# A change to a kernel

A Trainium2 kernel in raw Bass for eight cores. Each change is traced through the code before it is run; then its result is given, and at the end why.

## The inputs

The reference program's inputs, by name, type and shape, before any split over the cores:

~~~text
L0_attn_x: float32 [8, 4096, 1024]
L0_attn_W: float32 [1024, 1024]
L0_attn_b: float32 [1024]
L0_ffn_w1: float32 [4096, 1024]
L0_ffn_b1: float32 [4096]
L0_ffn_w2: float32 [1024, 4096]
L0_ffn_b2: float32 [1024]
L1_attn_Wk: float32 [1024, 1024]
L1_attn_Wv: float32 [1024, 1024]
L1_attn_Wo: float32 [1024, 1024]
L1_attn_freqs: float32 [1024]
L1_ffn_W_in: float32 [2040, 1024]
L1_ffn_b_in: float32 [2040]
L1_ffn_W_out: float32 [1024, 2040]
~~~

## The kernel

This version passes the check below. Parts that the changes do not touch are left out, as marked.

~~~python
import contextlib
import math
import numpy as np
import ml_dtypes
import concourse.bass as bass
import concourse.mybir as mybir
from concourse.bass_utils import run_bass_kernel_spmd
F32 = mybir.dt.float32
BF16 = mybir.dt.bfloat16
I32 = mybir.dt.int32
F8 = mybir.dt.float8e4
AF = mybir.ActivationFunctionType
ALU = mybir.AluOpType
AX = mybir.AxisListType
D = 1024
T = 4096
NKT = 8
NTT = 32
NCH = 8
TREE_DEPTH = 7
TREE_PAR = 8
N_NODES = 255
N_INNER = 127
NTILE = 2 * TREE_PAR
# ... lines 25 to 66 left out
def host_prep(inp):
    f32 = np.float32
    cont = np.ascontiguousarray
    c = {}
# ... lines 71 to 77 stand in the diff
    c["WvT"] = cont(inp["L1_attn_Wv"].astype(f32).T)
    c["WoT"] = cont(inp["L1_attn_Wo"].astype(f32).T)
    c["fr_col"] = cont(inp["L1_attn_freqs"].astype(f32).reshape(8, 128).T)
# ... lines 81 to 99 left out
    per_core = [{"x": cont(inp["L0_attn_x"].astype(f32)[i])} for i in range(8)]
# ... lines 101 to 107 stand in the diff
    "bin_col": ([128, NTILE], F32), "WoutT": ([NTILE * 128, 1024], F32),
    "identf": ([128, 128], F32), "ident": ([128, 128], BF16), "band": ([128, 146], F32),
    "eps_col": ([128, 1], F32),
# ... lines 111 to 113 left out
class Ctx:
# ... lines 115 to 138 stand in the diff
    turned = [(t, True) for t in range(s + 1, NCH)]
    plain = [(t, False) for t in range(s + 1)]
    out = []
    while turned or plain:
        if len(turned) >= len(plain):
            out.append(turned.pop(0))
        else:
            out.append(plain.pop(0))
    return out
FILL = [_fill_order(s) for s in range(NCH)]
def _n_turned(s):
# ... lines 150 to 156 stand in the diff
    def at(name, cols, dtype, off):
        return nc.alloc_sbuf_tensor_at("at_" + name, [128, cols], dtype, offset=base + off)
# ... lines 159 to 162 left out
    xn = at("xn", 2 * D, BF16, 160 * K)
# ... lines 164 to 169 left out
    warm = at("warm", 1, F32, 198 * K + 3872)
    rm = at("rm", 32 * 9, F32, 198 * K)
    nm = at("nm", 32, F32, 198 * K + 1152)
    identf = at("identf", 128, F32, 198 * K + 1280)
    onesf = at("onesf", 128, F32, 198 * K + 1792)
    ident = at("ident", 128, BF16, 198 * K + 2304)
# ... lines 176 to 181 left out
    bcol = at("bcol", 8, F32, 198 * K + 3200)
# ... lines 183 to 189 stand in the diff
    xr = at("xr", 2 * D, F32, 88 * K)
    b2bc = at("b2bc", D, F32, 172 * K)
    zp = at("zp", 1024, F32, 188 * K)
    def sem(name):
        return es.enter_context(nc.semaphore("at_" + name))
    es_ps = contextlib.ExitStack()
# ... lines 196 to 204 left out
    ld_c, ld_id, ld_b2 = sem("ld_c"), sem("ld_id"), sem("ld_b2")
    ld_w = [sem("ld_w%d" % g) for g in range(4)]
    ld_x = [sem("ld_x%d" % b) for b in range(4)]
    st_xT = sem("st_xT")
    st_e = [sem("st_e%d" % b) for b in range(4)]
    ld_e = [sem("ld_e%d" % b) for b in range(3)]
    ld_r = [sem("ld_r%d" % b) for b in range(2)]
    st_o = [sem("st_o%d" % b) for b in range(2)]
    pe_tx, pe_f, pe_tf, pe_e, pe_ct = sem("pe_tx"), sem("pe_f"), sem("pe_tf"), sem("pe_e"), sem("pe_ct")
    pe_mr, pe_t, pe_z, pe_c = sem("pe_mr"), sem("pe_t"), sem("pe_z"), sem("pe_c")
    act_sq, act_fe, act_tf = sem("act_sq"), sem("act_fe"), sem("act_tf")
    act_mr, act_x = sem("act_mr"), sem("act_x")
    dve_st, dve_ag, dve_rs, dve_n, dve_tx = sem("dve_st"), sem("dve_ag"), sem("dve_rs"), sem("dve_n"), sem("dve_tx")
    dve_mx, dve_cm, dve_ct, dve_nm, dve_dg = sem("dve_mx"), sem("dve_cm"), sem("dve_ct"), sem("dve_nm"), sem("dve_dg")
# ... lines 219 to 228 stand in the diff
        return (c0, c1 - c0, c0 - lo) if c1 > c0 else None
# ... lines 230 to 238 left out
    def sync_prog(sync):
# ... lines 240 to 256 left out
        for s in range(NCH):
            for pos, (t, turned) in enumerate(FILL[s]):
                g = 8 * s + pos
                a, b = min(s, t), max(s, t)
                for h in range(2):
                    n = 2 * _sb(a, b) + h
                    sync.wait_ge(st_e[n % 4], 16 * (n // 4 + 1))
                if g < 3:
                    sync.wait_ge(pe_e, 4 * _sb(g, 7) + 4)
# ... lines 266 to 272 stand in the diff
        gpsimd.memset(rm[:], -3.0e38).then_inc(gp_0, 1)
# ... lines 274 to 313 left out
        for q in range(NCH):
            for a in range(q + 1):
                for h in range(2):
# ... lines 317 to 319 left out
                    for m, (r, (c0, w, b0)) in enumerate(todo):
                        o = (n % 4) * 1024 + (r % 2) * 512 + c0
                        ins = gpsimd.tensor_add(out=est[:, o:o + w], in0=est[:, o:o + w], in1=band[:, b0:b0 + w])
                        if m == len(todo) - 1:
                            ins.then_inc(gp_band, 1)
                            n_b += 1
# ... lines 326 to 331 stand in the diff
                                total(0, pos)
# ... lines 333 to 336 left out
        def load_r(i):
            gpsimd.dma_start(out=xr[:, (i % 2) * D:(i % 2 + 1) * D], in_=x_dram[i * 128:(i + 1) * 128, :]).then_inc(ld_r[i % 2], 16)
        def add_b2(i):
            gpsimd.wait_ge(ld_r[i % 2], 16 * (i // 2 + 1))
            r = xr[:, (i % 2) * D:(i % 2 + 1) * D]
            gpsimd.tensor_add(out=r, in0=r, in1=b2bc[:]).then_inc(gp_b, 1)
        def row(i):
            gpsimd.wait_ge(dve_o, i + 1)
            gpsimd.dma_start(out=x1p_dram[i * 128:(i + 1) * 128, :],
                             in_=xr[:, (i % 2) * D:(i % 2 + 1) * D]).then_inc(st_o[i % 2], 16)
# ... lines 347 to 359 stand in the diff
            for r in range(4):
                order.append((8 * (r + 1) + 0.5, 1, r))
                if r:
                    order.append((8 * r + 4.5, 2, r))
# ... lines 364 to 377 stand in the diff
            tensor.wait_ge(dve_n, i + 1)
# ... lines 379 to 514 left out
    def act_prog(scalar):
        def root(pair):
            scalar.wait_ge(dve_ag, 2 * pair + 2)
            if pair >= 2:
                scalar.wait_ge(dve_rs, pair - 1)
            b = pair % 2
            v = st[:, b * 32:(b + 1) * 32].rearrange("p (i c) -> p i c", i=2)[:, :, 13]
            scalar.activation(out=sd[:, 2 * b:2 * b + 2], in_=v, func=AF.Sqrt, bias=epsc[:, 0:1]).then_inc(act_sq, 1)
# ... lines 523 to 534 left out
        def keep_m(s):
            scalar.wait_ge(pe_mr, s + 1)
# ... lines 537 to 542 stand in the diff
            if turned:
                ri = _n_turned(s) + sum(FILL[s][p][1] for p in range(pos))
                scalar.wait_ge(ld_e[g % 3], 16 * (g // 3 + 1))
                scalar.wait_ge(dve_nm, s + 1)
                if ri >= 2:
                    scalar.wait_ge(pe_t, 2 * ri - 2)
                else:
                    scalar.wait_ge(pe_f, 8 * NCH)
                    scalar.wait_ge(st_xT, 16 * NCH)
# ... lines 552 to 575 left out
        for q in range(NCH):
# ... lines 577 to 583 left out
            for a in range(q + 1):
                for r in range(4):
                    n = 4 * a + r
# ... lines 587 to 592 stand in the diff
                        for pos in range(8):
# ... lines 594 to 600 left out
    def dve_prog(vector):
# ... lines 602 to 613 left out
        def normalize(pair):
            b = pair % 2
            vector.wait_ge(act_sq, pair + 1)
            vector.reciprocal(out=rs[:, 2 * b:2 * b + 2], in_=sd[:, 2 * b:2 * b + 2]).then_inc(dve_rs, 1)
            for w in range(2):
                i = 2 * pair + w
                if i >= 4:
                    vector.wait_ge(pe_tx, i - 3)
                vector.wait_ge(dve_rs, pair + 1)
                vector.wait_ge(dve_ag, 2 * pair + 2)
                vector.tensor_scalar(out=xn_of(i), in0=xt[:, (i % 4) * D:(i % 4 + 1) * D],
                                     scalar1=st[:, b * 32 + w * 16 + 12:b * 32 + w * 16 + 13],
                                     scalar2=rs[:, 2 * b + w:2 * b + w + 1],
                                     op0=ALU.subtract, op1=ALU.mult).then_inc(dve_n, 1)
# ... lines 628 to 701 left out
        def inverse(s):
            vector.wait_ge(pe_z, s + 1)
            z = zt[:, (s % 2) * 4:(s % 2 + 1) * 4]
            if s < NCH - 1:
# ... lines 706 to 713 left out
                vector.reciprocal(out=inv[:, (s % 2) * 4:(s % 2 + 1) * 4], in_=z).then_inc(dve_inv, 1)
            else:
                vector.reciprocal(out=inv[:, (s % 2) * 4:(s % 2 + 1) * 4], in_=ptf[1][:, 0:4]).then_inc(dve_inv, 1)
        def rows(i):
            s, r = i // 4, i % 4
            vector.wait_ge(pe_c, i + 1)
            vector.wait_ge(gp_b, i + 1)
            vector.wait_ge(dve_inv, s + 1)
# ... lines 722 to 727 stand in the diff
            else:
                less(s, pos)
        vector.memset(epsc[:], LN_EPS).then_inc(dve_0, 1)
# ... lines 731 to 764 left out
        for s in range(NCH):
# ... lines 766 to 768 left out
            order = [(7.0, 2, 0)]
            for pos in range(8):
# ... lines 771 to 778 stand in the diff
                elif s + 1 < NCH:
# ... lines 780 to 788 stand in the diff
    K = 1024
# ... lines 790 to 814 stand in the diff
                                    ("cprod", 8, F32, 4), ("halfpi", 1, F32, 4), ("small", 40, F32, 4),
                                    ("smalli", 8, I32, 4)):
        at(name, cols, dtype, off)
        off += (cols * size + 31) // 32 * 32
    assert base + off <= nc.sbuf_usable_end - 32
    sems = {}
    for name in ("ld_const", "ld_iota", "ld_wv", "ld_wo", "ld_wout", "ld_win0", "ld_win1", "ld_win2", "ld_win3", "ld_xn0", "ld_xn1",
# ... lines 822 to 828 stand in the diff
    fg, fg_sem = ctx.fg, ctx.fg_sem
    fg_wv, fg_win, fg_wout, fg_wo, fg_xn = fg["wv"], fg["win"], fg["wout"], fg["wo"], fg["xn"]
    cosu, sinu, ang, turn_, turni, iota = fg["cosu"], fg["sinu"], fg["ang"], fg["turn"], fg["turni"], fg["iota"]
    freq, halfpi, rot, small, smalli, fg_ones = fg["freq"], fg["halfpi"], fg["rot"], fg["small"], fg["smalli"], fg["ones"]
    fg_const, fg_iota, fg_t, fg_act, fg_chain = (fg_sem["ld_const"], fg_sem["ld_iota"], fg_sem["dve_t"], fg_sem["act_t"],
                                                 fg_sem["dve_chain"])
# ... lines 835 to 866 stand in the diff
    st_x = [sem("st_x%d" % b) for b in range(4)]
# ... lines 868 to 874 stand in the diff
    xn1_out = xn1_dram.rearrange("p (k t) -> p k t", k=NKT)
    def sync_prog(sync):
        d = ctx.t
        def load_xc(q):
# ... lines 879 to 896 stand in the diff
                sync.wait_ge(dve_t, j + 1)
# ... lines 898 to 902 left out
            if i < NTT:
                if i == 1:
                    sync.dma_start(out=freq[:], in_=d["d_fr_col"]).then_inc(fg_const, 16)
                    sync.dma_start(out=halfpi[:], in_=d["d_halfpi"]).then_inc(fg_const, 16)
# ... lines 907 to 917 stand in the diff
                sync.wait_ge(dve_x, i + 1)
                sync.dma_start(out=x1_dram[i * 128:(i + 1) * 128, :], in_=xo[:, (i % 4) * D:(i % 4 + 1) * D]).then_inc(st_x[i % 4], 16)
                if i == 4 * (NCH - 1):
                    sync.wait_ge(pe_h, NTT * NCH)
                    load_xn1(1)
# ... lines 923 to 939 stand in the diff
# ... lines 940 to 943 left out
        gpsimd.wait_ge(pe_h, NTT * NCH)
        gpsimd.dma_start(out=fg_wout[:].rearrange("p (k n) -> p k n", k=NTILE),
                         in_=d["d_WoutT"].rearrange("(k p) n -> p k n", p=128)).then_inc(fg_sem["ld_wout"], 16)
        gpsimd.wait_ge(pe_o, NTT)
# ... lines 948 to 950 left out
    def pe_prog(tensor):
        def turn(i):
# ... lines 953 to 955 left out
            else:
                tensor.wait_ge(dve_a2, 1)
            dst = pt[i % 2].bitcast(BF16)
            for k in range(NKT):
# ... lines 960 to 1029 stand in the diff
            scalar.wait_ge(dve_b, i + 1)
            scalar.activation(out=c[:, 14:15], in_=c[:, 13:14], func=AF.Sqrt, bias=epsc[:, 0:1]).then_inc(act_q, 1)
        def table(h):
            c = slice(h * 2048, (h + 1) * 2048)
            scalar.wait_ge(fg_t, 1 + h)
            scalar.activation(out=sinu[:, c], in_=ang[:], func=AF.Sin).then_inc(fg_act, 1)
            scalar.wait_ge(fg_act, 3 * h + 1)
            scalar.activation(out=ang[:], in_=ang[:], func=AF.Abs).then_inc(fg_act, 1)
            scalar.wait_ge(fg_act, 3 * h + 2)
            scalar.activation(out=cosu[:, c], in_=ang[:], func=AF.Sin, scale=-1.0, bias=halfpi[:, 0:1]).then_inc(fg_act, 1)
        def table_ends():
            scalar.wait_ge(fg_t, 3)
            scalar.activation(out=rot[:, 8:16], in_=small[:, 0:8], func=AF.Sin).then_inc(fg_act, 1)
            scalar.activation(out=small[:, 8:16], in_=small[:, 0:8], func=AF.Abs).then_inc(fg_act, 1)
# ... lines 1044 to 1088 stand in the diff
            if c == 0:
                vector.tensor_reduce(out=sum2[:], in_=w, op=ALU.add, axis=AX.X, apply_absolute_value=True).then_inc(dve_2, 1)
            else:
                vector.wait_ge(dve_2, c)
                vector.tensor_reduce(out=a2[:], in_=w, op=ALU.add, axis=AX.X, apply_absolute_value=True).then_inc(dve_p, 1)
                vector.wait_ge(dve_p, c)
# ... lines 1095 to 1108 stand in the diff
        ins.then_inc(dve_a2, 1)
        def keep(i):
            vector.wait_ge(pe_t, i + 1)
            if i >= 2:
                vector.wait_ge(st_n[i % 2], 16 * (i // 2))
            vector.tensor_copy(out=xs[:, (i % 2) * D:(i % 2 + 1) * D], in_=pt[i % 2].bitcast(BF16)[:]).then_inc(dve_t, 1)
        def normalize(i):
            x = xo[:, (i % 4) * D:(i % 4 + 1) * D]
            c = st[:, (i % 2) * 16:(i % 2 + 1) * 16]
            vector.wait_ge(act_q, i + 1)
            vector.reciprocal(out=c[:, 15:16], in_=c[:, 14:15]).then_inc(dve_i, 1)
            vector.wait_ge(dve_i, i + 1)
            if i >= 2:
                vector.wait_ge(pe_t, i - 1)
            vector.tensor_scalar(out=xnb[:, (i % 2) * D:(i % 2 + 1) * D], in0=x, scalar1=c[:, 12:13],
                                 scalar2=c[:, 15:16], op0=ALU.subtract, op1=ALU.mult).then_inc(dve_n, 1)
# ... lines 1125 to 1145 left out
        def table(h):
            if h == 0:
                link(vector.memset(fg_ones[:], 1.0))
                vector.wait_ge(fg_const, 16 * 5)
                vector.wait_ge(fg_iota, 16)
            else:
                vector.wait_ge(fg_act, 3 * h)
            for k in range(4):
                link(vector.tensor_scalar(out=ang[:, k * 512:(k + 1) * 512], in0=iota[:],
                                          scalar1=freq[:, 4 * h + k:4 * h + k + 1], scalar2=None, op0=ALU.mult))
            vector.wait_ge(fg_chain, n_t)
            angles(ang[:], turn_[:], turni[:])
        def table_ends():
            link(vector.tensor_scalar(out=small[:, 0:8], in0=freq[:], scalar1=512.0, scalar2=None, op0=ALU.mult))
            vector.wait_ge(fg_chain, n_t)
            angles(small[:, 0:8], small[:, 16:24], smalli[:])
# ... lines 1162 to 1180 stand in the diff
            vector.wait_ge(dve_g, i + 1)
            vector.tensor_add(out=x, in0=po[i % 2][:], in1=x).then_inc(dve_o, 1)
            vector.wait_ge(dve_o, i + 1)
            vector.bn_stats(out=c[:, 0:6], in_=x[:, 0:512])
# ... lines 1185 to 1193 stand in the diff
    ctx.ff = dict(xnb=xnb, xs=xs, pt1=pt[1], ident=ident, st_n=st_n, st_x=st_x, pe_o=pe_o, pe_t=pe_t, dve_o=dve_o, dve_n=dve_n,
                  dve_t=dve_t)
def stage_fg(ctx, xn1_dram, x1_dram, out_dram):
    nc, bl, es = ctx.nc, ctx.block, ctx.es
    fg, fg_sem, ff = ctx.fg, ctx.fg_sem, ctx.ff
    wv, wo, win, wout, xn = fg["wv"], fg["wo"], fg["win"], fg["wout"], fg["xn"]
    cosu, sinu, vv, prod, sums = fg["cosu"], fg["sinu"], fg["vv"], fg["prod"], fg["sums"]
    acts, dec, paths, need, binc = fg["acts"], fg["dec"], fg["paths"], fg["need"], fg["binc"]
    ones, carry, rot, cprod = fg["ones"], fg["carry"], fg["rot"], fg["cprod"]
# ... lines 1203 to 1214 stand in the diff
    ld_xn = [fg_sem["ld_xn%d" % b] for b in range(2)]
    ld_x1 = [sem("ld_x1%d" % b) for b in range(4)]
    st_out = [sem("st_out%d" % b) for b in range(4)]
    pe_l, pe_m, pe_v, pe_o = sem("pe_l"), sem("pe_m"), sem("pe_v"), sem("pe_o")
    act_s, act_v, act_t = sem("act_s"), sem("act_v"), fg_sem["act_t"]
    dve_dec, dve_msk, dve_ev = sem("dve_dec"), sem("dve_msk"), sem("dve_ev")
    dve_p, dve_q, dve_s, dve_m, dve_r = sem("dve_p"), sem("dve_q"), sem("dve_s"), sem("dve_m"), sem("dve_r")
    gp_c, gp_x, gp_0 = sem("gp_c"), sem("gp_x"), sem("gp_0")
# ... lines 1223 to 1289 left out
                    tensor.wait_ge(ff["dve_o"], NTT - 1)
# ... lines 1291 to 1341 left out
                tensor.wait_ge(ff["dve_o"], NTT)
# ... lines 1343 to 1387 left out
    def dve_prog(vector):
# ... lines 1389 to 1448 left out
        for q in range(NCH):
# ... lines 1450 to 1473 left out
            for h in range(4):
                if q + 1 < NCH:
                    rotor(q + 1, h)
                if h:
# ... lines 1478 to 1484 stand in the diff
    "x1p_h": ([T, D], F32),
# ... lines 1486 to 1491 stand in the diff
    es = contextlib.ExitStack()
    with es:
        dram = {}
        for nm in IN_NAMES:
            shape, dt = CONST_SPECS[nm]
            dram["d_" + nm] = nc.dram_tensor(nm, shape, dt, kind="ExternalInput").ap()
        dram["d_x"] = nc.dram_tensor("x", [T, D], F32, kind="ExternalInput").ap()
        for nm, (shape, dt) in HBM_T.items():
            dram["d_" + nm] = nc.dram_tensor(nm, shape, dt, kind="Internal").ap()
        dram["d_out"] = nc.dram_tensor("out", [T, D], F32, kind="ExternalOutput").ap()
# ... lines 1502 to 1511 stand in the diff
def kernel(**inputs):
# ... lines 1513 to 1518 left out
~~~

## The check

Each version is built for the chip and then run in the instruction-level simulator with its race detector on. The run must end, and the outputs must be finite and agree with the reference within bounds. A version can fail by a data race, a semaphore race, a deadlock, NaN or inf, wrong values, a read of memory that it has not written, or a refusal by the build. The simulator fills memory that was never written with NaN and refuses most reads of bytes that still belong to an earlier tile. The race detector takes semaphore waits and drains, with what follows from them, as order. Queue order serves between TensorE's matmuls and transposes, except in the row-tile case below; on another engine it does not order a compute instruction's write after an earlier compute instruction's read, whatever the distance. It also counts as data races, when nothing orders them, two engines on one PSUM bank and 32-partition quadrant, reads included; two matmuls from different row tiles of one tiling mode into one bank and quadrant; and two Pool instructions in which different Q7 cores both read or both write the same 16 partitions, the cores being counted from each operand's start partition. A wait on an engine's compute instruction covers its earlier compute instructions. Most reads of SBUF or PSUM bytes last written under another tensor's name are refused, padding included.

## Change 1, to the kernel above

~~~diff
--- before.py
+++ after.py
@@ -71,7 +71,8 @@
     _ = inp["L1_attn_Wk"]
     c["Wn"] = cont(inp["L0_attn_W"].astype(f32))
     c["b_col"] = cont(inp["L0_attn_b"].astype(f32).reshape(8, 128).T)
-    c["w1T"] = cont(inp["L0_ffn_w1"].astype(f32).T)
+    c["w1T"] = cont(inp["L0_ffn_w1"].astype(f32).reshape(8, 512, 8, 128).transpose(3, 0, 2, 1).reshape(128, 8 * 4096))
+    c["w1N"] = cont(inp["L0_ffn_w1"].astype(f32).reshape(8, 4, 128, 1024).transpose(2, 0, 1, 3).reshape(128, 8 * 4096))
     c["b1_col"] = cont(inp["L0_ffn_b1"].astype(f32).reshape(32, 128).T)
     c["w2T"] = cont(inp["L0_ffn_w2"].astype(f32).T)
     c["b2_row"] = cont(inp["L0_ffn_b2"].astype(f32).reshape(1, 1024))
@@ -101,7 +102,7 @@
     return c, per_core
 CONST_SPECS = {
     "Wn": ([1024, 1024], F32), "b_col": ([128, 8], F32),
-    "w1T": ([1024, 4096], F32), "b1_col": ([128, 32], F32),
+    "w1T": ([128, 8 * 4096], F32), "w1N": ([128, 8 * 4096], F32), "b1_col": ([128, 32], F32),
     "w2T": ([4096, 1024], F32), "b2_row": ([1, 1024], F32),
     "WvT": ([1024, 1024], F32), "WoT": ([1024, 1024], F32),
     "fr_col": ([128, 8], F32), "WinT": ([1024, NTILE * 128], F32),
@@ -115,24 +116,6 @@
     def __init__(self, nc, es, block):
         self.nc, self.es, self.block = nc, es, block
         self.t = {}
-        self.bar = [es.enter_context(nc.semaphore("bar_" + e)) for e in ("sp", "pe", "dve", "act", "pool")]
-        self.bars = 0
-def barrier(ctx):
-    bl = ctx.block
-    ctx.bars += 1
-    n = ctx.bars
-    def meet(me):
-        def prog(eng):
-            eng.nop().then_inc(ctx.bar[me], 1)
-            for other in range(5):
-                if other != me:
-                    eng.wait_ge(ctx.bar[other], n)
-        return prog
-    bl.sync(meet(0))
-    bl.tensor(meet(1))
-    bl.vector(meet(2))
-    bl.scalar(meet(3))
-    bl.gpsimd(meet(4))
 def _sb(a, b):
     return b * (b + 1) // 2 + a
 def _fill_order(s):
@@ -150,7 +133,7 @@
     return sum(NCH - 1 - r for r in range(s))
 def _n_plain(s):
     return sum(r + 1 for r in range(s))
-def stage_attn(ctx, x_dram, xn_dram, e_dram, x1p_dram):
+def stage_attn(ctx, x_dram, xn_dram, e_dram, x1p_dram, s1_dram):
     nc, bl, es = ctx.nc, ctx.block, ctx.es
     base = (nc.sbuf_base + 31) // 32 * 32
     K = 1024
@@ -183,7 +166,11 @@
     epsc = at("epsc", 1, F32, 198 * K + 3232)
     band = at("band", 146, F32, 198 * K + 3264)
     zc = at("zc", 2 * 512, F32, 202 * K)
-    assert base + 206 * K <= nc.sbuf_usable_end - 32
+    a1 = at("a1", NTT, F32, 207 * K + 256)
+    assert base + 207 * K + 768 <= nc.sbuf_usable_end - 32
+    w1s = [at("w1s0", 4096, BF16, 120 * K), at("w1s1", 4096, BF16, 56 * K)]
+    sg = at("sg", 2 * 2048, F8, 202 * K)
+    w1n = at("w1n", 4096, BF16, 176 * K)
     aT = [at("aT0", 8 * 2048, BF16, 128 * K), at("aT1", 8 * 2048, BF16, 96 * K)]
     a16 = at("a16", 2 * 2048, BF16, 164 * K)
     ein = [at("ein%d" % b, 2048, F32, (64 + 8 * b) * K) for b in range(3)]
@@ -219,10 +206,15 @@
     dve_sub, dve_te = sem("dve_sub"), sem("dve_te")
     dve_inv, dve_o, dve_1, dve_0 = sem("dve_inv"), sem("dve_o"), sem("dve_1"), sem("dve_0")
     gp_0, gp_band, gp_b, gp_z, gp_zp = sem("gp_0"), sem("gp_band"), sem("gp_b"), sem("gp_z"), sem("gp_zp")
+    ld_s = [[sem("ld_s%d%d" % (b, p)) for p in range(2)] for b in range(2)]
+    st_s = [sem("st_s%d" % p) for p in range(2)]
+    ld_n, act_s, dve_a, dve_a1 = sem("ld_n"), sem("act_s"), sem("dve_a"), sem("dve_a1")
     N_C = 3
     def xn_of(i):
         return (xn if i % 4 < 2 else xn2)[:, (i % 2) * D:(i % 2 + 1) * D]
     n_half = 2 * _sb(7, 7) + 2
+    def e_half(a, q, r):
+        return 2 * _sb(a, q) + r // 2
     def bands(a, b, r):
         lo = (4 * a + r) * 128 - 9 - 512 * b
         c0, c1 = max(lo, 0), min(lo + 146, 512)
@@ -266,7 +258,6 @@
                 else:
                     sync.wait_ge(act_x, g - 2)
                 sync.dma_start(out=ein[g % 3][:], in_=e_dram[_sb(a, b)]).then_inc(ld_e[g % 3], 16)
-        sync.wait_ge(st_xT, 16 * NCH)
     bl.sync(sync_prog)
     def pool_prog(gpsimd):
         d = ctx.t
@@ -326,6 +317,16 @@
                             gpsimd.wait_ge(gp_band, n_b)
                     gpsimd.dma_start(out=e_dram[_sb(a, q)][:, h * 1024:(h + 1) * 1024],
                                      in_=est[:, (n % 4) * 1024:(n % 4 + 1) * 1024]).then_inc(st_e[n % 4], 16)
+                    for p in range(2):
+                        c = (n - 3 - 3 * p) // 6
+                        if n == 6 * c + 3 + 3 * p and 0 <= c < 8:
+                            if c >= 2:
+                                gpsimd.wait_ge(act_s, 2 * (c - 2) + p + 1)
+                            gpsimd.dma_start(out=w1s[c % 2][:, p * 2048:(p + 1) * 2048],
+                                             in_=d["d_w1T"][:, (2 * c + p) * 2048:(2 * c + p + 1) * 2048]).then_inc(ld_s[c % 2][p], 16)
+                    if q == NCH - 1 and a == 0 and h == 0:
+                        for p in range(2):
+                            gpsimd.wait_ge(st_s[p], 16 * 8)
                     if q == NCH - 1:
                         for pos in range(8):
                             if 2 * a + h == (11 + 3 * pos) // 2 - 2 * (pos == 7) and not FILL[0][pos][1]:
@@ -347,13 +348,17 @@
             if i and i + 1 < NTT:
                 gpsimd.wait_ge(st_o[(i + 1) % 2], 16 * ((i + 1) // 2))
                 load_r(i + 1)
+        def load_n(c):
+            if c:
+                gpsimd.wait_ge(dve_a, 4 * c)
+            gpsimd.dma_start(out=w1n[:], in_=d["d_w1N"][:, c * 4096:(c + 1) * 4096]).then_inc(ld_n, 16)
         load_r(0)
         load_r(1)
         gpsimd.wait_ge(ld_b2, 16)
         add_b2(0)
         add_b2(1)
         for s in range(NCH):
-            order = []
+            order = [(1.0, 3, 0)]
             for pos in range(8):
                 if s + 1 < NCH and not FILL[s + 1][pos][1]:
                     order.append((3 * pos + 7.5, 0, pos))
@@ -364,14 +369,14 @@
                 elif s:
                     order.append((4.5, 2, 0))
             for _, kind, n in sorted(order):
-                if kind == 0:
+                if kind == 3:
+                    load_n(s)
+                elif kind == 0:
                     total(s + 1, n)
                 elif kind == 1:
                     row(4 * s + n)
                 elif 4 * s + n >= 2:
                     add_b2(4 * s + n)
-        for b in range(2):
-            gpsimd.wait_ge(st_o[b], 16 * NTT // 2)
     bl.gpsimd(pool_prog)
     def pe_prog(tensor):
         def turn_x(i):
@@ -537,6 +542,15 @@
             if s >= 2:
                 scalar.wait_ge(dve_sub, _n_plain(s - 1))
             scalar.copy(out=mrow[:, (s % 2) * 512:(s % 2 + 1) * 512], in_=ptf[0][:]).then_inc(act_mr, 1)
+        def sign1(c, p):
+            scalar.wait_ge(ld_s[c % 2][p], 16 * (c // 2 + 1))
+            if c:
+                scalar.wait_ge(st_s[p], 16 * c)
+            scalar.activation(out=sg[:, p * 2048:(p + 1) * 2048], in_=w1s[c % 2][:, p * 2048:(p + 1) * 2048],
+                              func=AF.Sign, saturate=False).then_inc(act_s, 1)
+        def keep_s(c, p):
+            scalar.wait_ge(act_s, 2 * c + p + 1)
+            scalar.dma_start(out=s1_dram[c][:, p * 1024:(p + 1) * 1024], in_=sg.bitcast(BF16)[:, p * 1024:(p + 1) * 1024]).then_inc(st_s[p], 16)
         def weigh(s, pos):
             g = 8 * s + pos
             t, turned = FILL[s][pos]
@@ -587,6 +601,15 @@
                     copy_e(a, q, r)
                     if n < 4:
                         copy_tf(4 * q + n)
+                    if r % 2 == 1:
+                        at_half = e_half(a, q, r)
+                        for c in range(8):
+                            for p in range(2):
+                                if at_half == 6 * c + 12 + p:
+                                    keep_s(c, p)
+                            for p in range(2):
+                                if at_half == 6 * c + 11 + p:
+                                    sign1(c, p)
                     if q == NCH - 1:
                         if n == 8:
                             keep_m(0)
@@ -722,6 +745,10 @@
             x = xr[:, (i % 2) * D:(i % 2 + 1) * D]
             vector.scalar_tensor_tensor(out=x, in0=pfe[i % 2][:], scalar=inv[:, (s % 2) * 4 + r:(s % 2) * 4 + r + 1],
                                         in1=x, op0=ALU.mult, op1=ALU.add).then_inc(dve_o, 1)
+        def size1(c, jj):
+            vector.wait_ge(ld_n, 16 * (c + 1))
+            vector.tensor_reduce(out=a1[:, 4 * c + jj:4 * c + jj + 1], in_=w1n[:, jj * 1024:(jj + 1) * 1024], op=ALU.add,
+                                 axis=AX.X, apply_absolute_value=True).then_inc(dve_a, 1)
         def item(s, pos):
             if FILL[s][pos][1]:
                 keep_a(s, pos)
@@ -771,8 +798,12 @@
                 order.append((3 * pos + 5.5, 0, pos))
             for r in range(3):
                 order.append((8 * (r + 1) + 0.5, 1, r))
+            for jj in range(4):
+                order.append((3 * jj + 13.0, 3, jj))
             for _, kind, n in sorted(order):
-                if kind == 1:
+                if kind == 3:
+                    size1(s, n)
+                elif kind == 1:
                     rows(4 * s + n)
                 elif kind == 2:
                     inverse(s)
@@ -780,9 +811,14 @@
                     item(s + 1, n)
             if s + 2 < NCH:
                 spread(s + 2)
+            if s == NCH - 1:
+                vector.wait_ge(dve_a, 4 * NCH)
+                vector.tensor_scalar(out=a1[:], in0=a1[:], scalar1=1.0 / D, scalar2=None, op0=ALU.mult).then_inc(dve_a1, 1)
             rows(4 * s + 3)
     bl.vector(dve_prog)
     es_ps.close()
+    ctx.at = dict(a1=a1, warm=warm, epsc=epsc, st_xT=st_xT, st_s=st_s, st_o=st_o, pe_t=pe_t, pe_c=pe_c, pe_mr=pe_mr, act_mr=act_mr,
+                  dve_te=dve_te, dve_ct=dve_ct, dve_inv=dve_inv, dve_o=dve_o, dve_a=dve_a, dve_a1=dve_a1, gp_b=gp_b, gp_z=gp_z)
 def place_fg(ctx):
     nc, es = ctx.nc, ctx.es
     base = (nc.sbuf_base + 31) // 32 * 32
@@ -790,25 +826,25 @@
     t = {}
     def at(name, cols, dtype, off):
         t[name] = nc.alloc_sbuf_tensor_at("fg_" + name, [128, cols], dtype, offset=base + off)
-    at("wout", NTILE * 1024, BF16, 0)
-    at("wo", NKT * 1024, BF16, 32 * K)
-    at("msk", NTILE * 512, BF16, 48 * K)
-    at("win", NKT * NTILE * 128, BF16, 64 * K)
+    at("wout", NTILE * 1024, BF16, 128 * K)
+    at("wo", NKT * 1024, BF16, 64 * K)
+    at("msk", NTILE * 512, BF16, 80 * K)
+    at("win", NKT * NTILE * 128, BF16, 32 * K)
     at("wv", NKT * 1024, BF16, 96 * K)
     at("cosu", NKT * 512, BF16, 112 * K)
     at("sinu", NKT * 512, BF16, 120 * K)
-    at("xn", 2 * NKT * 512, BF16, 128 * K)
-    at("rr", 2 * NKT * 512, BF16, 144 * K)
-    at("vv", NKT * 512, BF16, 160 * K)
-    at("sums", 2 * 1024, F32, 168 * K)
+    at("xn", 2 * NKT * 512, BF16, 160 * K)
+    at("rr", 2 * NKT * 512, BF16, 0)
+    at("vv", NKT * 512, BF16, 16 * K)
+    at("sums", 2 * 1024, F32, 24 * K)
     at("xo", 4 * D, F32, 176 * K)
     at("prod", 2 * 1024, BF16, 192 * K)
     at("acts", 4 * 512, BF16, 196 * K)
     at("dec", 2 * 512, BF16, 200 * K)
-    at("ang", 2048, F32, 64 * K)
-    at("turn", 2048, F32, 72 * K)
-    at("turni", 2048, I32, 80 * K)
-    at("iota", 512, F32, 88 * K)
+    at("ang", 2048, F32, 32 * K)
+    at("turn", 2048, F32, 40 * K)
+    at("turni", 2048, I32, 48 * K)
+    at("iota", 512, F32, 56 * K)
     off = 205 * K + 256
     for name, cols, dtype, size in (("ones", 512, BF16, 2), ("paths", 256, BF16, 2), ("binc", NTILE, F32, 4),
                                     ("carry", 16, F32, 4), ("rot", 16, F32, 4), ("need", 2, F32, 4), ("freq", NKT, F32, 4),
@@ -822,7 +858,7 @@
                  "act_t", "dve_t", "dve_chain"):
         sems[name] = es.enter_context(nc.semaphore("fg_" + name))
     ctx.fg, ctx.fg_sem = t, sems
-def stage_ffn(ctx, xn_dram, x1p_dram, x1_dram, xn1_dram):
+def stage_ffn(ctx, xn_dram, x1p_dram, s1_dram, x1_dram, xn1_dram):
     nc, bl, es = ctx.nc, ctx.block, ctx.es
     base = (nc.sbuf_base + 31) // 32 * 32
     K = 1024
@@ -835,32 +871,34 @@
     fg_ldxn = [fg_sem["ld_xn0"], fg_sem["ld_xn1"]]
     def at(name, cols, dtype, off):
         return nc.alloc_sbuf_tensor_at("ff_" + name, [128, cols], dtype, offset=base + off)
-    sw1 = at("sw1", NKT * T, F8, 0)
-    sw2 = at("sw2", NTT * 1024, F8, 32 * K)
-    wst = at("wst", 4 * 4096, BF16, 64 * K)
-    xc = at("xc", 2 * NKT * 512, BF16, 128 * K)
-    hC = at("hC", NTT * 512, BF16, 144 * K)
+    hCs = [at("hC%d" % b, NTT * 512, BF16, 32 * b * K) for b in range(2)]
+    sw2 = at("sw2", NTT * 1024, F8, 64 * K)
+    wst = at("wst", 4 * 4096, BF16, 96 * K)
+    sw1 = at("sw1", NKT * T, F8, 128 * K)
+    xc = at("xc", 2 * NKT * 512, BF16, 160 * K)
     xo = at("xo", 4 * D, F32, 176 * K)
     a2 = at("a2", D, F32, 192 * K)
     xnb = at("xnb", 2 * D, BF16, 196 * K)
     xs = at("xs", 2 * D, BF16, 200 * K)
-    ident = at("ident", 128, BF16, 204 * K)
-    ones = at("ones", 128, F32, 204 * K + 256)
-    b1 = at("b1", NTT, F32, 204 * K + 768)
-    a1 = at("a1", NTT, F32, 204 * K + 896)
+    ones = at("ones", 128, F32, 204 * K)
+    b1 = at("b1", NTT, F32, 207 * K + 384)
+    ident = at("ident", 128, BF16, 207 * K + 512)
     st = at("st", 2 * 16, F32, 204 * K + 1024)
     epsc = at("epsc", 2, F32, 204 * K + 1152)
-    sum1 = at("sum1", 2 * 512, F32, 200 * K)
     sum2 = at("sum2", D, F32, 196 * K)
-    assert base + 205 * K + 192 <= nc.sbuf_usable_end - 32
+    assert base + 207 * K + 768 <= nc.sbuf_usable_end - 32
+    att = ctx.at
+    a1, at_st_o, at_dve_o = att["a1"], att["st_o"], att["dve_o"]
+    def hC(q):
+        return hCs[q == 1]
     def sem(name):
         return es.enter_context(nc.semaphore("ff_" + name))
     es_ps = contextlib.ExitStack()
+    po = [es_ps.enter_context(nc.psum_tensor("ff_po%d" % b, [128, 1024], F32)) for b in range(2)]
     ph = [es_ps.enter_context(nc.psum_tensor("ff_ph%d" % b, [128, 512], F32)) for b in range(2)]
     pt = [es_ps.enter_context(nc.psum_tensor("ff_pt%d" % b, [128, 512], F32)) for b in range(2)]
-    po = [es_ps.enter_context(nc.psum_tensor("ff_po%d" % b, [128, 1024], F32)) for b in range(2)]
     ld_c = sem("ld_c")
-    ld_w1 = [sem("ld_w1%d" % c) for c in range(8)]
+    ld_s1 = [sem("ld_s1%d" % c) for c in range(8)]
     ld_w2 = [sem("ld_w2%d" % c) for c in range(8)]
     ld_xc = [sem("ld_xc%d" % b) for b in range(2)]
     ld_x = [sem("ld_x%d" % b) for b in range(4)]
@@ -868,7 +906,7 @@
     st_n = [sem("st_n%d" % b) for b in range(2)]
     pe_a, pe_h, pe_o, pe_t = sem("pe_a"), sem("pe_h"), sem("pe_o"), sem("pe_t")
     act_s, act_h = sem("act_s"), sem("act_h")
-    dve_0, dve_1, dve_2, dve_a1, dve_a2 = sem("dve_0"), sem("dve_1"), sem("dve_2"), sem("dve_a1"), sem("dve_a2")
+    dve_0, dve_2, dve_a2 = sem("dve_0"), sem("dve_2"), sem("dve_a2")
     dve_o, dve_x, dve_b, dve_g = sem("dve_o"), sem("dve_x"), sem("dve_b"), sem("dve_g")
     dve_p, dve_i, dve_n, dve_t, act_q = sem("dve_p"), sem("dve_i"), sem("dve_n"), sem("dve_t"), sem("act_q")
     xn_src = xn_dram.rearrange("p (k t) -> p k t", k=NKT)
@@ -879,18 +917,33 @@
             sync.dma_start(out=xc[:, (q % 2) * 4096:(q % 2 + 1) * 4096].rearrange("p (k t) -> p k t", k=NKT),
                            in_=xn_src[:, :, q * 512:(q + 1) * 512]).then_inc(ld_xc[q % 2], 16)
         def load_x(i):
+            sync.wait_ge(at_st_o[i % 2], 16 * (i // 2 + 1))
             sync.dma_start(out=xo[:, (i % 4) * D:(i % 4 + 1) * D], in_=x1p_dram[i * 128:(i + 1) * 128, :]).then_inc(ld_x[i % 4], 16)
         def load_xn1(q):
             for b in range(2):
                 sync.wait_ge(st_n[b], 16 * 2 * (q + 1))
             sync.dma_start(out=fg_xn[:, q * 4096:(q + 1) * 4096].rearrange("p (k t) -> p k t", k=NKT),
                            in_=xn1_out[:, :, q * 512:(q + 1) * 512]).then_inc(fg_ldxn[q], 16)
-        load_xc(0)
         sync.dma_start(out=ident[:], in_=d["d_ident"]).then_inc(ld_c, 16)
         sync.dma_start(out=b1[:], in_=d["d_b1_col"]).then_inc(ld_c, 16)
-        load_xc(1)
+        sync.wait_ge(att["st_xT"], 16 * NCH)
+        sync.wait_ge(att["pe_t"], 2 * _n_turned(NCH))
+        load_xc(0)
+        for p in range(2):
+            sync.wait_ge(att["st_s"][p], 16 * 8)
+        sync.wait_ge(att["pe_c"], 4 * (NCH - 1))
+        for c in range(8):
+            sync.dma_start(out=sw1.bitcast(BF16)[:, c * 2048:(c + 1) * 2048], in_=s1_dram[c]).then_inc(ld_s1[c], 16)
+        sync.wait_ge(att["dve_a"], 4 * NCH)
+        sync.wait_ge(att["gp_z"], _n_plain(NCH))
         for i in range(4):
             load_x(i)
+        sync.wait_ge(att["gp_b"], NTT)
+        load_xc(1)
+        sync.wait_ge(pe_h, NTT)
+        load_xc(2)
+        sync.wait_ge(pe_h, 2 * NTT)
+        load_xc(3)
         for i in range(NTT + 1):
             if i >= 2:
                 j = i - 2
@@ -907,11 +960,12 @@
                     sync.dma_start(out=fg["binc"][:], in_=d["d_bin_col"]).then_inc(fg_const, 16)
                     sync.dma_start(out=fg["paths"][:], in_=d["d_paths"]).then_inc(fg_const, 16)
                     sync.dma_start(out=fg["need"][:], in_=d["d_need"]).then_inc(fg_const, 16)
-                    sync.wait_ge(act_s, 16)
+                if i == 8:
+                    sync.wait_ge(pe_o, 8)
                     sync.dma_start(out=iota[:], in_=d["d_iota512_row"][0:1, :].partition_broadcast(128)).then_inc(fg_iota, 16)
-                if i % 4 == 0 and 1 <= i // 4 < NCH - 1:
-                    sync.wait_ge(pe_h, NTT * (i // 4))
-                    load_xc(i // 4 + 1)
+                if i % 4 == 0 and 2 <= i // 4 < NCH - 2:
+                    sync.wait_ge(pe_h, NTT * (i // 4 + 1))
+                    load_xc(i // 4 + 2)
                 if i == 4 * (NCH - 1):
                     sync.wait_ge(pe_h, NTT * (NCH - 1))
                     load_xn1(0)
@@ -923,17 +977,15 @@
     bl.sync(sync_prog)
     def pool_prog(gpsimd):
         d = ctx.t
-        for c in range(16):
+        gpsimd.wait_ge(att["pe_c"], NTT)
+        for c in range(8):
             if c >= 4:
-                gpsimd.wait_ge(act_s, c - 3)
-            w = wst[:, (c % 4) * 4096:(c % 4 + 1) * 4096]
-            if c < 8:
-                gpsimd.dma_start(out=w.rearrange("p (k n) -> p k n", k=NKT),
-                                 in_=d["d_w1T"].rearrange("(k p) n -> p k n", p=128)[:, :, c * 512:(c + 1) * 512]).then_inc(ld_w1[c], 16)
-            else:
-                gpsimd.dma_start(out=w.rearrange("p (j n) -> p j n", j=4),
-                                 in_=d["d_w2T"].rearrange("(j p) n -> p j n", p=128)[:, 4 * c - 32:4 * c - 28, :]).then_inc(ld_w2[c - 8], 16)
-        gpsimd.wait_ge(act_s, 16)
+                gpsimd.wait_ge(act_s, 4 * (c - 3))
+                gpsimd.wait_ge(dve_2, c - 3)
+            gpsimd.dma_start(out=wst[:, (c % 4) * 4096:(c % 4 + 1) * 4096].rearrange("p (j n) -> p j n", j=4),
+                             in_=d["d_w2T"].rearrange("(j p) n -> p j n", p=128)[:, 4 * c:4 * c + 4, :]).then_inc(ld_w2[c], 16)
+        gpsimd.wait_ge(act_s, NTT)
+        gpsimd.wait_ge(dve_2, 8)
         gpsimd.dma_start(out=fg_wv[:].rearrange("p (k n) -> p k n", k=NKT),
                          in_=d["d_WvT"].rearrange("(k p) n -> p k n", p=128)).then_inc(fg_sem["ld_wv"], 16)
         gpsimd.wait_ge(fg_act, 9)
@@ -960,70 +1012,78 @@
                 ins = tensor.transpose(dst[:, k * 128:(k + 1) * 128],
                                        xnb[:, (i % 2) * D + k * 128:(i % 2) * D + (k + 1) * 128], ident[:])
             ins.then_inc(pe_t, 1)
-        tensor.wait_ge(dve_0, 1)
-        tensor.wait_ge(ld_c, 32)
-        for q in range(NCH):
+        def layer1(q):
             tensor.wait_ge(ld_xc[q % 2], 16 * (q // 2 + 1))
             for j in range(NTT):
                 r = NTT * q + j
+                c = j // 4
                 if q == 0 and j % 4 == 0:
-                    c = j // 4
-                    tensor.wait_ge(dve_1, c + 1)
-                    if c:
-                        tensor.wait_ge(dve_a1, c)
-                    for b in range(4):
-                        ins = tensor.matmul(pt[0][:, b:b + 1], sum1[:, (c % 2) * 512 + b * 128:(c % 2) * 512 + (b + 1) * 128],
-                                            ones[:, 0:1], start=True, stop=True)
-                    ins.then_inc(pe_a, 1)
-                    tensor.wait_ge(act_s, c + 1)
+                    tensor.wait_ge(ld_s1[c], 16)
                 if r >= 2:
                     tensor.wait_ge(act_h, r - 1)
+                elif r == 0:
+                    tensor.wait_ge(att["dve_te"], 2 * _n_turned(NCH))
+                    tensor.wait_ge(att["dve_ct"], NCH - 1)
                 for k in range(NKT):
-                    ins = tensor.matmul(ph[r % 2][:], sw1[:, k * T + j * 128:k * T + (j + 1) * 128],
+                    o = c * 4096 + k * 512 + (j % 4) * 128
+                    ins = tensor.matmul(ph[r % 2][:], sw1[:, o:o + 128],
                                         xc[:, (q % 2) * 4096 + k * 512:(q % 2) * 4096 + (k + 1) * 512],
                                         start=(k == 0), stop=(k == NKT - 1))
                 ins.then_inc(pe_h, 1)
+        def layer2(q):
             for s in range(4):
                 i = 4 * q + s
                 if i >= 2:
                     tensor.wait_ge(dve_o, i - 1)
+                else:
+                    tensor.wait_ge(at_dve_o, NTT - 1 + i)
+                if i == 0:
+                    tensor.wait_ge(act_s, NTT)
                 for n in range(2):
                     for j in range(NTT):
-                        if s == 0 and n == 0:
-                            if q == 0 and j % 4 == 0:
-                                tensor.wait_ge(act_s, 8 + j // 4 + 1)
-                            if j == 0 or j >= NTT - 2:
-                                tensor.wait_ge(act_h, NTT * q + max(j + 1, NTT - 2))
+                        if s == 0 and n == 0 and (j == 0 or j >= NTT - 2):
+                            tensor.wait_ge(act_h, NTT * q + max(j + 1, NTT - 2))
                         ins = tensor.matmul(po[i % 2][:, n * 512:(n + 1) * 512],
-                                            hC[:, j * 512 + s * 128:j * 512 + (s + 1) * 128],
+                                            hC(q)[:, j * 512 + s * 128:j * 512 + (s + 1) * 128],
                                             sw2[:, j * 1024 + n * 512:j * 1024 + (n + 1) * 512],
                                             start=(j == 0), stop=(j == NTT - 1))
-                    if s == 0 and n == 0 and q:
+                    if s == 0 and n == 0 and q >= 2:
                         turn(i - 1)
                 ins.then_inc(pe_o, 1)
                 if i == 0:
+                    tensor.wait_ge(dve_0, 2)
                     tensor.wait_ge(dve_2, 8)
-                    tensor.wait_ge(dve_a1, 8)
+                    tensor.wait_ge(att["act_mr"], NCH)
+                    tensor.wait_ge(att["dve_inv"], NCH)
                     for n in range(2):
                         ins = tensor.matmul(pt[n][:], ones[:], sum2[:, n * 512:(n + 1) * 512], start=True, stop=True)
                     ins.then_inc(pe_a, 1)
-                if s:
+                if s or q == 1:
                     turn(i - 1)
+        layer1(0)
+        layer1(1)
+        tensor.wait_ge(ld_c, 32)
+        layer2(0)
+        layer2(1)
+        for q in range(2, NCH):
+            layer1(q)
+            layer2(q)
     bl.tensor(pe_prog)
     def act_prog(scalar):
-        def sign1(c):
-            scalar.wait_ge(ld_w1[c], 16)
-            scalar.wait_ge(dve_1, c + 1)
-            scalar.activation(out=sw1[:].rearrange("p (k n) -> p k n", k=NKT)[:, :, c * 512:(c + 1) * 512],
-                              in_=wst[:, (c % 4) * 4096:(c % 4 + 1) * 4096].rearrange("p (k n) -> p k n", k=NKT), func=AF.Sign, saturate=False).then_inc(act_s, 1)
+        def sign2(j):
+            scalar.wait_ge(ld_w2[j // 4], 16)
+            if j == 24:
+                for b in range(2):
+                    scalar.wait_ge(at_st_o[b], 16 * NTT // 2)
+            o = j % 16 * 1024
+            scalar.activation(out=sw2[:, j * 1024:(j + 1) * 1024], in_=wst[:, o:o + 1024], func=AF.Sign,
+                              saturate=False).then_inc(act_s, 1)
         def gelu(q, j):
             r = NTT * q + j
             scalar.wait_ge(pe_h, r + 1)
-            if q == 0 and j % 4 == 0:
-                scalar.wait_ge(dve_a1, j // 4 + 1)
-            if q and j == 0:
+            if q >= 2 and j == 0:
                 scalar.wait_ge(pe_o, 4 * q)
-            scalar.activation(out=hC[:, j * 512:(j + 1) * 512], in_=ph[r % 2][:], func=AF.Gelu,
+            scalar.activation(out=hC(q)[:, j * 512:(j + 1) * 512], in_=ph[r % 2][:], func=AF.Gelu,
                               scale=a1[:, j:j + 1], bias=b1[:, j:j + 1]).then_inc(act_h, 1)
         def root(i):
             c = st[:, (i % 2) * 16:(i % 2 + 1) * 16]
@@ -1044,45 +1104,33 @@
             scalar.wait_ge(fg_act, 8)
             scalar.activation(out=rot[:, 0:8], in_=small[:, 8:16], func=AF.Sin, scale=-1.0,
                               bias=halfpi[:, 0:1]).then_inc(fg_act, 1)
+        scalar.activation(out=att["warm"][:], in_=att["epsc"][:, 0:1], func=AF.Gelu)
         scalar.wait_ge(ld_c, 32)
-        scalar.wait_ge(dve_0, 2)
-        sign1(0)
-        for c in range(8):
-            if c + 1 < 8:
-                sign1(c + 1)
-            for j in range(4):
-                gelu(0, 4 * c + j)
-        for c in range(8):
-            scalar.wait_ge(ld_w2[c], 16)
-            scalar.wait_ge(dve_2, c + 1)
-            scalar.activation(out=sw2[:, c * 4096:(c + 1) * 4096], in_=wst[:, (c % 4) * 4096:(c % 4 + 1) * 4096], func=AF.Sign, saturate=False).then_inc(act_s, 1)
-        for q in range(NCH):
-            if q:
-                for j in range(NTT):
-                    gelu(q, j)
-                root(4 * q - 1)
-            if q == 1:
+        scalar.wait_ge(att["dve_a1"], 1)
+        for r in range(2 * NTT):
+            gelu(r // NTT, r % NTT)
+            for j in range(NTT):
+                if r == 8 + 7 * j // 4:
+                    sign2(j)
+        for i in range(7):
+            if i == 0:
+                scalar.wait_ge(dve_0, 2)
+            root(i)
+        for q in range(2, NCH):
+            for j in range(NTT):
+                gelu(q, j)
+            root(4 * q - 1)
+            if q == 2:
                 scalar.wait_ge(fg_const, 16 * 5)
-            if 1 <= q <= 2:
-                table(q - 1)
-            if q == 2:
+            if q <= 3:
+                table(q - 2)
+            if q == 3:
                 table_ends()
             for s in range(3):
                 root(4 * q + s)
         root(NTT - 1)
     bl.scalar(act_prog)
     def dve_prog(vector):
-        def size1(c):
-            vector.wait_ge(ld_w1[c], 16)
-            if c >= 2:
-                vector.wait_ge(pe_a, c - 1)
-            vector.tensor_reduce(out=sum1[:, (c % 2) * 512:(c % 2 + 1) * 512],
-                                 in_=wst[:, (c % 4) * 4096:(c % 4 + 1) * 4096].rearrange("p (k n) -> p n k", k=NKT),
-                                 op=ALU.add, axis=AX.X, apply_absolute_value=True).then_inc(dve_1, 1)
-        def alpha1(c):
-            vector.wait_ge(pe_a, c + 1)
-            vector.tensor_scalar(out=a1[:, 4 * c:4 * c + 4], in0=pt[0][:, 0:4], scalar1=1.0 / D, scalar2=None,
-                                 op0=ALU.mult).then_inc(dve_a1, 1)
         def size2(c):
             vector.wait_ge(ld_w2[c], 16)
             w = wst[:, (c % 4) * 4096:(c % 4 + 1) * 4096].rearrange("p (j n) -> p n j", j=4)
@@ -1095,14 +1143,9 @@
                 vector.tensor_add(out=sum2[:], in0=sum2[:], in1=a2[:]).then_inc(dve_2, 1)
         vector.memset(ones[:], 1.0).then_inc(dve_0, 1)
         vector.memset(epsc[:], LN_EPS).then_inc(dve_0, 1)
-        size1(0)
-        for c in range(8):
-            if c + 1 < 8:
-                size1(c + 1)
-            alpha1(c)
         for c in range(8):
             size2(c)
-        vector.wait_ge(pe_a, 9)
+        vector.wait_ge(pe_a, 1)
         vector.wait_ge(dve_2, 8)
         for n in range(2):
             ins = vector.tensor_scalar(out=a2[:, n * 512:(n + 1) * 512], in0=pt[n][:], scalar1=1.0 / T, scalar2=None, op0=ALU.mult)
@@ -1162,19 +1205,19 @@
         for i in range(NTT):
             x = xo[:, (i % 4) * D:(i % 4 + 1) * D]
             c = st[:, (i % 2) * 16:(i % 2 + 1) * 16]
-            if i and i % 4 == 0:
-                normalize(i - 1)
-            if i == 4:
+            if i == 8:
                 table(0)
-            elif i == 8:
+            elif i == 12:
                 table(1)
                 table_ends()
+            if i >= 8 and i % 4 == 0:
+                normalize(i - 1)
             vector.wait_ge(pe_o, i + 1)
             if i == 0:
                 vector.wait_ge(dve_a2, 1)
-            if i and i % 4 == 0:
+            if i >= 8 and i % 4 == 0:
                 keep(i - 1)
-            elif i % 4 >= 2:
+            elif i >= 2 and (i < 8 or i % 4 >= 2):
                 keep(i - 2)
             vector.tensor_mul(out=po[i % 2][:], in0=po[i % 2][:], in1=a2[:]).then_inc(dve_g, 1)
             vector.wait_ge(ld_x[i % 4], 16 * (i // 4 + 1))
@@ -1185,9 +1228,9 @@
             vector.bn_stats(out=c[:, 6:12], in_=x[:, 512:1024]).then_inc(dve_x, 1)
             vector.wait_ge(dve_x, i + 1)
             vector.bn_aggr(out=c[:, 12:14], in_=c[:, 0:12]).then_inc(dve_b, 1)
-            if i % 4 != 3 or i == NTT - 1:
+            if i % 4 != 3 or i == 3 or i == NTT - 1:
                 normalize(i)
-            if i % 4 == 3:
+            if i % 4 == 3 and i > 3:
                 keep(i - 1)
     bl.vector(dve_prog)
     es_ps.close()
@@ -1203,12 +1246,12 @@
     msk, rr, xo = fg["msk"], fg["rr"], fg["xo"]
     def sem(name):
         return es.enter_context(nc.semaphore("fg_" + name))
+    ps2 = es.enter_context(nc.psum_tensor("fg_ps2", [128, 512], F32))
+    ps3 = es.enter_context(nc.psum_tensor("fg_ps3", [128, 512], F32))
+    po = es.enter_context(nc.psum_tensor("fg_po", [128, 1024], F32))
     ps0 = es.enter_context(nc.psum_tensor("fg_ps0", [128, 512], F32))
     ps1 = es.enter_context(nc.psum_tensor("fg_ps1", [128, 512], F32))
     pm = es.enter_context(nc.psum_tensor("fg_pm", [128, 1024], F32))
-    ps2 = es.enter_context(nc.psum_tensor("fg_ps2", [128, 512], F32))
-    ps3 = es.enter_context(nc.psum_tensor("fg_ps3", [128, 512], F32))
-    po = es.enter_context(nc.psum_tensor("fg_po", [128, 1024], F32))
     ps = [ps0, ps1, ps2, ps3]
     ld_const, ld_wv, ld_wo, ld_wout = fg_sem["ld_const"], fg_sem["ld_wv"], fg_sem["ld_wo"], fg_sem["ld_wout"]
     ld_win = [fg_sem["ld_win%d" % g] for g in range(4)]
@@ -1478,7 +1521,7 @@
                     evict(4 * q + h - 1)
             evict(4 * q + 3)
     bl.vector(dve_prog)
-IN_NAMES = ["Wn", "w1T", "w2T", "WvT", "WoT", "WinT", "WoutT", "ident", "identf", "eps_col", "b_col", "b1_col", "fr_col",
+IN_NAMES = ["Wn", "w1T", "w1N", "w2T", "WvT", "WoT", "WinT", "WoutT", "ident", "identf", "eps_col", "b_col", "b1_col", "fr_col",
             "band", "b2_row", "iota512_row", "paths", "need", "halfpi", "bin_col"]
 HBM_T = {
     "xnC_h": ([128, NKT * T], BF16),
@@ -1486,6 +1529,7 @@
     "x1_h": ([T, D], F32),
     "xn1C_h": ([128, NKT * T], BF16),
     "e_h": ([36, 128, 2048], F32),
+    "s1_h": ([8, 128, 2048], BF16),
 }
 def build():
     nc = bass.Bass("TRN2", target_bir_lowering=False)
@@ -1502,10 +1546,9 @@
         block = es.enter_context(nc.Block())
         ctx = Ctx(nc, es, block)
         ctx.t.update(dram)
-        stage_attn(ctx, ctx.t["d_x"], ctx.t["d_xnC_h"], ctx.t["d_e_h"], ctx.t["d_x1p_h"])
-        barrier(ctx)
+        stage_attn(ctx, ctx.t["d_x"], ctx.t["d_xnC_h"], ctx.t["d_e_h"], ctx.t["d_x1p_h"], ctx.t["d_s1_h"])
         place_fg(ctx)
-        stage_ffn(ctx, ctx.t["d_xnC_h"], ctx.t["d_x1p_h"], ctx.t["d_x1_h"], ctx.t["d_xn1C_h"])
+        stage_ffn(ctx, ctx.t["d_xnC_h"], ctx.t["d_x1p_h"], ctx.t["d_s1_h"], ctx.t["d_x1_h"], ctx.t["d_xn1C_h"])
         stage_fg(ctx, ctx.t["d_xn1C_h"], ctx.t["d_x1_h"], ctx.t["d_out"])
     return nc
 _BUILT = []
~~~

### Trace

1. The hunks in order.
 - host_prep, CONST_SPECS, IN_NAMES: `w1T` re-laid as [128, 32768], `w1N` added.
 - Ctx: `barrier` and its five semaphores go.
 - stage_attn buffers: `a1` (207K+256), `w1s` (120K, 56K), `sg` (202K), `w1n` (176K); semaphores `ld_s`, `st_s`, `ld_n`, `act_s`, `dve_a`, `dve_a1`.
 - Pool: `w1s` loads, `load_n`, final waits removed. ACT: `sign1`, `keep_s`. DVE: `size1`, the scaling of `a1`.
 - place_fg: offsets permuted.
 - stage_ffn: offsets and PSUM order permuted, two `hC` buffers, `sw1` loaded from `s1_h`, layer 1 of q=0,1 ahead of layer 2, `sign2` per tile, new normalize/keep order.
 - stage_fg: PSUM allocation order only. HBM: `s1_h`.

2. Layouts. w1 `.reshape(8, 512, 8, 128).transpose(3, 0, 2, 1)` is [p, c, k, n]. The matmul uses `o = c * 4096 + k * 512 + (j % 4) * 128`, which selects chunk c, block k, column group j%4. A half is 2048 columns, or 2048 F8 bytes, which is 1024 bf16 columns in `keep_s`; a chunk is 2048 bf16 columns in both `s1_h` and `sw1.bitcast(BF16)`. `w1N` is [p, c, jj, 1024], so `a1[:, 4c+jj]` is the sum for row 128(4c+jj)+p, the column gelu reads. The mean divides by D=1024. The values agree.

3. Sign pipeline. Pool loads half (c,p) at n=6c+3+3p; ACT signs at 6c+11+p and stores at 6c+12+p. First trip: load at 3 and 6, sign at 11 and 12, store at 12 and 13. Last, c=7: load at 45 and 48, sign at 53 and 54, store at 54 and 55, of 72 halves.
 - Reuse of `w1s` at c=7: the wait is `act_s` 11 or 12, met by sign1(5) at 41 and 42. ACT is ahead of Pool there, so no cycle.
 - `sg` reuse: `wait_ge(st_s[p], 16 * c)` follows the store of c-1, issued earlier on ACT.
 - The DMA is ordered after the sign by `wait_ge(act_s, 2 * c + p + 1)`, and each `ld_s[b][p]` has one load in flight.
 - `sg` shares 202K to 206K with `zc`. Pool waits `st_s` for 128 after issuing half 56, before the totals, and the last store is at half 55. Closed.

4. Does `w1s0` collide with `aT1` (96K to 128K)? Its last reader is sign1(6,1) at half 48. Later ACT keep_s calls wait on `act_s`, covering these reads before ACT proceeds to the weights phase. The earlier users of 120K, 56K and 176K are in left-out lines.

5. `w1n`. load_n(s) is first in Pool's iteration s and waits `dve_a` 4s. Pool's previous iteration ended with row(4s-1), which waits `dve_o` 4s, given by DVE's rows at the end of its iteration, after size1. In the other direction, size1(s,0) waits 16(s+1) on `ld_n`, already issued at Pool's order 1.0. No cycle at s=0, 1 or 7. The in-place scaling of `a1` waits `dve_a` 32.

6. Space. fg's small list from 205K+256: ones 1024, paths 512, binc 64, carry 64, rot 64, need 32, freq 32, cprod 32, halfpi 32, small 160, smalli 32, total 2048. It ends at 207K+256, where `a1` starts. `a1` ends at +384, `b1` at +512, `ident` at +768: 212736 bytes. With 208 KiB usable, 212992-32-212736 leaves 224 bytes for `base`. The value of `sbuf_base` is not printed, so a small refusal risk stays open.

7. Without the barrier, what protects attention's bytes?
 - xc0 (160K to 168K) over `xn` and `a16`: sync waits `st_xT` and `pe_t` 56, two per 28 turned tiles. xc1 (168K to 176K) over `a16` and `b2bc`: `gp_b` 32 is added.
 - `sw1` (128K to 160K) over `aT0`: `pe_c` 28 ends s=6, the last even s.
 - `xo` (176K to 192K) over `w1n` and `zp`: `dve_a` 32 and `gp_z` 36. The increments of `gp_z` are left out.
 - `wst` (96K to 128K) over `aT1`: `pe_c` 32.
 - `sw2` (64K to 96K) over `ein` and `xr`: sign2 follows `ld_w2`, itself after `pe_c` 32; tile 24 starts at 88K, `xr`'s offset, and there `st_o` 256 is awaited.
 - `x1p_h` reads: `load_x` waits `at_st_o[i % 2]` at 16(i//2+1); the Pool waits before reusing a slot, so counts are not mixed.
 - `s1_h` reads wait for `st_s` 128.

8. The new `scalar.activation(out=att["warm"][:]...)` has no increment. Can DVE's `sum2` write race it? `sum2` ends at 200K; `epsc` is at 201K+160 and `warm` at 201K+800. The overlap is with `xs` (200K to 204K), whose first write is keep(0), after `pe_t` 1. PE's turn follows waits on `act_h`, incremented after the warm activation. Closed. `ones`, `st` and the new `epsc` lie over `zc`; DVE has waited `pe_z` in inverse(7) and `pe_c` 32 in rows(31).

9. PSUM. po takes banks 0-3, ph 4-5, pt 6-7. Layer 2 waits attention's `dve_o` 31 then 32, matching `pfe[i % 2]` rows 30 and 31. ph waits `dve_te` and `dve_ct`; pt waits `act_mr` and `dve_inv`, the readers of `ptf[0]` and `ptf[1]`. Attention's allocation is left out. fg now places ps2, ps3, po, ps0, ps1, pm on banks 0, 1, 2-3, 4, 5, 6-7, keeping its old partners.

10. Deadlock in the first passes? Layer 1 for q=0,1 needs 64 gelus; sign2(31) falls at 8+217//4=62, so `act_s` 32 arrives in that loop. sign2(16) at r=36 needs load 4, which needs `act_s` 4 and `dve_2` 1, both earlier. PE then gives `pe_o` 1 and the alpha matmul, DVE gives `dve_a2`, and ACT runs roots 0-6.
 - Turns: i=1,2,3 do 0,1,2; i=4 does 3 (`q == 1`); i=5,6,7 do 4,5,6; i=8 does 7 in mid-row. Normalize(3) is at DVE i=3 and normalize(7) at the start of i=8, before its `pe_o` 9 wait.
 - Keeps: i=2..7 take 0..5, i=7 also 6, i=8 takes 7, i=10 takes 8, i=11 takes 9 and 10. None is skipped.
 - At i=8 sync needs `dve_t` 7 (keep(6), DVE i=7) and `pe_o` 8 before `iota`, so DVE's table(0) is fed. ACT's root(7) precedes its table(0), and DVE issues table(0) before normalize(7). At i=12 `fg_act` 3 is already due.

11. Reuse within ffn. `hC(q)` uses 32K to 64K only for q=1, finished at `pe_o` 8; DVE passed that at i=7 before `ang`, `turn` and `turni`, and `iota` waits it explicitly. gelu for q≥2 waits `pe_o` 4q before hC0. xc: chunks 2 and 3 wait `pe_h` 32 and 64; i=8 loads 4 after 96; i=20 loads 7 after 192. `wv` waits both readers of `wst`; `sinu`'s writes follow `fg_t`, which descends from PE's `act_s` 32 wait. `wout` over `sw1` waits all `pe_h`; `rr`, `vv`, `sums` now cover hC0 as they covered `hC` before.

12. Operands: Sign writes F8 in SBUF, casting loads go from Pool as SWDGE requires, the store goes from ACT without a cast, and `a1` is read under its own name. Nothing failing was found. The riskiest new access is `sum2`/`xs` and the tables over dead attention and hC1 bytes, closed by `pe_c` 32, for `xs` also by `pe_t` 1, and by `sync.wait_ge(pe_o, 8)`. The open risks are left-out occupants, attention's PSUM order and the tight top of SBUF. The forecast is that the version passes.

Verdict before the run: it passes the check (chance of passing: 77 in 100).

### Result

The version passed the check. It also gave the right result on a Trainium2 chip.

## Why change 1 passed

A near version read memory that it had not written, or went out of bounds:

~~~text
RuntimeError: Attempt to read data for sbuf tensor at_sg_b_75 (id: 37) accessed memory that's potentially conflicting with
  - at_sg_74 (line 141, 
~~~

From that version to this one:

~~~diff
--- before.py
+++ after.py
@@ -171,5 +171,4 @@
     w1s = [at("w1s0", 4096, BF16, 120 * K), at("w1s1", 4096, BF16, 56 * K)]
     sg = at("sg", 2 * 2048, F8, 202 * K)
-    sg_b = at("sg_b", 2 * 1024, BF16, 202 * K)
     w1n = at("w1n", 4096, BF16, 176 * K)
     aT = [at("aT0", 8 * 2048, BF16, 128 * K), at("aT1", 8 * 2048, BF16, 96 * K)]
@@ -552,5 +551,5 @@
         def keep_s(c, p):
             scalar.wait_ge(act_s, 2 * c + p + 1)
-            scalar.dma_start(out=s1_dram[c][:, p * 1024:(p + 1) * 1024], in_=sg_b[:, p * 1024:(p + 1) * 1024]).then_inc(st_s[p], 16)
+            scalar.dma_start(out=s1_dram[c][:, p * 1024:(p + 1) * 1024], in_=sg.bitcast(BF16)[:, p * 1024:(p + 1) * 1024]).then_inc(st_s[p], 16)
         def weigh(s, pos):
             g = 8 * s + pos
@@ -877,5 +876,4 @@
     wst = at("wst", 4 * 4096, BF16, 96 * K)
     sw1 = at("sw1", NKT * T, F8, 128 * K)
-    sw1_b = at("sw1_b", NKT * T // 2, BF16, 128 * K)
     xc = at("xc", 2 * NKT * 512, BF16, 160 * K)
     xo = at("xo", 4 * D, F32, 176 * K)
@@ -936,5 +934,5 @@
         sync.wait_ge(att["pe_c"], 4 * (NCH - 1))
         for c in range(8):
-            sync.dma_start(out=sw1_b[:, c * 2048:(c + 1) * 2048], in_=s1_dram[c]).then_inc(ld_s1[c], 16)
+            sync.dma_start(out=sw1.bitcast(BF16)[:, c * 2048:(c + 1) * 2048], in_=s1_dram[c]).then_inc(ld_s1[c], 16)
         sync.wait_ge(att["dve_a"], 4 * NCH)
         sync.wait_ge(att["gp_z"], _n_plain(NCH))
~~~

The easiest break was the sign matrix's change of type. `sign1` writes `sg` as F8, and `keep_s` must move the same bytes as bf16. The near version declared a second tensor, `sg_b`, at the same offset 202 K. ACT wrote `sg` and the store read `sg_b`; the message names exactly that pair, `at_sg_b_75` against `at_sg_74`. The rule comes from the check: "Most reads of SBUF or PSUM bytes last written under another tensor's name are refused, padding included".

Here `in_=sg.bitcast(BF16)[:, p * 1024:(p + 1) * 1024]` re-types the view and keeps the tensor, so the read falls under the name that wrote. The near version had the same shape again: the load wrote `sw1_b` and the matmul read `sw1`. Its run stopped earlier, so that refusal was not run; it is likely by the same rule. `out=sw1.bitcast(BF16)[:, c * 2048:(c + 1) * 2048]` removes it.

The order of the bytes is a separate matter. `scalar.wait_ge(act_s, 2 * c + p + 1)` puts the store after the sign, `scalar.wait_ge(st_s[p], 16 * c)` guards the reuse of each half, and `tensor.wait_ge(ld_s1[c], 16)` puts the matmul after the load. With the barrier gone, `att["pe_c"]` at 28 protects `aT0` under `sw1`.

The trace in hindsight. The forecast was right. Steps 3, 7 and 10 carry it: the sign pipeline, the waits that replace the barrier, and the order of turns and keeps. Step 2 used both bitcasts only to compare widths, and step 12 tested the name rule for `a1` alone, so the line that the near version shows to be decisive was not credited. Steps 4, 7 and 9 rested partly on left-out lines: the earlier users of 56K, 120K and 176K, the increments of `gp_z`, and attention's PSUM allocation. Step 6 left the space open with 224 bytes for `base`. The result settles all of these for this build and run.

To carry over. When a change stores a buffer under one dtype and reads it under another, check that both go through one tensor, by `bitcast`, and not through two tensors allocated at one offset; then check the waits that order the write and the read.
